# A change to a kernel

A Trainium2 kernel in Tile. Each change is traced through the code before it is run; then its result is given, and at the end why.

## The inputs

From the reference program:

~~~python
kernel_name = 'mk_perceiver_d4_seqx_r4_0a58b2'
~~~

The reference program's inputs, by name, type and shape:

~~~text
x: float32 [1, 128, 256]
ctx_768: float32 [1, 12544, 192]
mask_BxS2_bf1: bool [1, 12544]
L0_xattn_Wq: float32 [256, 256]
L0_xattn_Wk: float32 [192, 256]
L0_xattn_Wv: float32 [192, 256]
L0_xattn_Wo: float32 [256, 256]
L0_attn_W_qkv: float32 [768, 256]
L0_attn_b_qkv: float32 [768]
L0_attn_W_out: float32 [256, 256]
L0_attn_b_out: float32 [256]
L0_attn_W_gate: float32 [256, 256]
L0_attn_b_gate: float32 [256]
L0_attn_scale_gain: float32 [11, 16]
L0_attn_W_qscale: float32 [11, 16]
L0_attn_identity_bypass: float32 [16]
L0_ffn_gate_w: float32 [8, 256]
L0_ffn_w_gate: float32 [8, 1024, 256]
L0_ffn_w_up: float32 [8, 1024, 256]
L0_ffn_w_down: float32 [8, 256, 1024]
L1_xattn_Wq: float32 [256, 256]
L1_xattn_bq: float32 [256]
L1_xattn_Wk: float32 [192, 256]
L1_xattn_bk: float32 [256]
L1_xattn_Wv: float32 [192, 256]
L1_xattn_bv: float32 [256]
L1_xattn_Wo: float32 [256, 256]
L1_xattn_bo: float32 [256]
L1_attn_w_qkv: float32 [256, 768]
L1_attn_wo: float32 [256, 256]
L1_attn_lambda_q1: float32 [16]
L1_attn_lambda_q2: float32 [16]
L1_attn_lambda_k1: float32 [16]
L1_attn_lambda_k2: float32 [16]
L1_attn_norm_w: float32 [16, 16]
L1_ffn_router_w: float32 [8, 256]
L1_ffn_w1: float32 [8, 1024, 256]
L1_ffn_b1: float32 [8, 1024]
L1_ffn_w2: float32 [8, 256, 1024]
L1_ffn_b2: float32 [8, 256]
L2_xattn_Wq: float32 [256, 256]
L2_xattn_bq: float32 [256]
L2_xattn_Wk: float32 [192, 256]
L2_xattn_bk: float32 [256]
L2_xattn_Wv: float32 [192, 256]
L2_xattn_bv: float32 [256]
L2_xattn_Wo: float32 [256, 256]
L2_xattn_bo: float32 [256]
L2_attn_wq: float32 [256, 256]
L2_attn_wk: float32 [256, 256]
L2_attn_wv: float32 [256, 256]
L2_attn_wo: float32 [256, 256]
L2_ffn_Ws: float32 [256, 8]
L2_ffn_bs: float32 [8]
L2_ffn_W1: float32 [8, 256, 1024]
L2_ffn_b1: float32 [8, 1024]
L2_ffn_W2: float32 [8, 1024, 256]
L2_ffn_b2: float32 [8, 256]
L3_xattn_Wq: float32 [256, 1024]
L3_xattn_Wk: float32 [192, 1024]
L3_xattn_Wv: float32 [192, 1024]
L3_xattn_Wo: float32 [1024, 256]
L3_xattn_bo: float32 [256]
L3_xattn_q_down: float32 [256, 32]
L3_xattn_q_up: float32 [32, 1024]
L3_xattn_q_alpha: float32 [1]
L3_xattn_k_down: float32 [192, 32]
L3_xattn_k_up: float32 [32, 1024]
L3_xattn_k_alpha: float32 [1]
L3_xattn_v_down: float32 [192, 32]
L3_xattn_v_up: float32 [32, 1024]
L3_xattn_v_alpha: float32 [1]
L3_xattn_o_down: float32 [1024, 32]
L3_xattn_o_up: float32 [32, 256]
L3_xattn_o_alpha: float32 [1]
L3_xattn_Wk_ipa: float32 [192, 1024]
L3_xattn_Wv_ipa: float32 [192, 1024]
L3_attn_w_q: float32 [16, 64, 256]
L3_attn_w_k: float32 [16, 64, 256]
L3_attn_w_v: float32 [16, 64, 256]
L3_attn_w_o: float32 [1024, 256]
L3_ffn_Wg: float32 [256, 8]
L3_ffn_W1: float32 [8, 256, 1024]
L3_ffn_b1: float32 [8, 1024]
L3_ffn_W2: float32 [8, 1024, 256]
L3_ffn_b2: float32 [8, 256]
L3_ffn_Ws1: float32 [256, 1024]
L3_ffn_bs1: float32 [1024]
L3_ffn_Ws2: float32 [1024, 256]
L3_ffn_bs2: float32 [256]
~~~

## The kernel

This version passes the check below. Parts that the changes do not touch are left out, as marked.

~~~python
import math
from contextlib import ExitStack, contextmanager
import numpy as np
import concourse.bacc as bacc
import concourse.bass as bass
import concourse.tile as tile
from concourse import mybir
from concourse.bass_utils import run_bass_kernel_spmd
from concourse.masks import make_identity
F32 = mybir.dt.float32
BF16 = mybir.dt.bfloat16
U32 = mybir.dt.uint32
U8 = mybir.dt.uint8
AF = mybir.ActivationFunctionType
ALU = mybir.AluOpType
AX = mybir.AxisListType
PSUM = bass.MemoryType.PSUM
P = 128
D = 256
CD = 192
CB = CD - P
H = 16
S2 = 12544
SB = 512
HB = SB // 2
NSB = -(-S2 // SB)
EARLY = 8
PAIRS = [list(range(b, min(b + 2, NSB))) for b in range(0, NSB, 2)]
GROUPS3 = 8
N_IPA = 4
NE = 8
FF = 1024
RANK = 32
N_SCALES = 11
D4 = [0.4829629131445341, 0.8365163037378079, 0.2241438680420134, -0.1294095225512604]
LAMBDA_INIT = 0.8
CLAMP = 10000.0
NEG = -1.0e30
def bc(ap, axis, n):
    ap = ap.unsqueeze(axis)
    shape = list(ap.shape)
    shape[axis] = n
    return ap.to_broadcast(shape)
class Keys:
# ... lines 45 to 51 stand in the diff
        return [(i, slice(i * CB, i * CB + CB)) for i in range(2) if S2 - b * SB > i * HB]
    def lay(self, pool):
        self.net.queue = self.nc.sync
        self.rest = {}
        for i in range(EARLY, NSB):
            k = pool.tile([P, SB], F32, tag=f"kT{i}", name="kT", bufs=1)
            v = pool.tile([P, 4 * 8 * 17], F32, tag=f"v{i}", name="v", bufs=1)
            self.rest[i] = (k, v)
            self.net.ones_in(v)
    def slot(self, b):
        return self.net.first[b] if b < EARLY else self.rest[b]
    def kT(self, b):
        return self.slot(b)[0]
    def v(self, b):
# ... lines 66 to 99 stand in the diff
            self.nc.scalar.copy(to, p)
        else:
            self.nc.scalar.activation(to, p, AF.Identity, bias=self.bias[:, g : g + 1])
    def keep_values(self, g, b, p):
# ... lines 104 to 134 stand in the diff
            self.values_into(p, g, low, blocks)
        for j, b in enumerate(blocks):
            self.keep_values(g, b, p[:, : len(self.halves(b)), j * HB : (j + 1) * HB])
class KeysInTurn(Keys):
    def __init__(self, net, wk, wv):
        self.net, self.nc, self.wk, self.wv = net, net.nc, wk, wv
        self.context = net.context((GROUPS3 + 1) * NSB, 2)
        self.first = {}
    def copied(self, to, p, blocks):
        n = len(self.halves(blocks[-1]))
        to = to.rearrange("p j i x -> p i j x")[:, :n, : len(blocks)]
        self.nc.scalar.copy(to, p.rearrange("p i (j x) -> p i j x", j=2)[:, :n, : len(blocks)])
    def early(self):
        for i, t in enumerate(self.net.first_whole):
            blocks = PAIRS[i]
            p = self.net.early_pair()
            for low in range(2):
                self.keys_into(p, 0, low, blocks)
            k = t[:, : 2 * SB].rearrange("p (j i x) -> p j i x", j=2, i=2)
            self.copied(k, p, blocks)
            self.first[i] = k
class Net:
    def __init__(self, tc, d, ctx):
        self.tc, self.nc, self.d, self.ctx = tc, tc.nc, d, ctx
        pool = lambda name, bufs, **kw: ctx.enter_context(tc.tile_pool(name=name, bufs=bufs, **kw))
        self.cp = pool("const", 1)
        self.wsp = pool("wsmall", 4)
        self.rowp = pool("rows", 2)
        self.xp = pool("xres", 2)
        self.ap = pool("act", 2)
        self.sp = pool("stat", 4)
        self.ahead = pool("ahead", 1)
        self.broad = pool("broad", 1)
        self.banks = ExitStack()
        self.turn = 0
        self.queue = self.nc.sync
    @contextmanager
    def in_order(self, *engines):
        traced = self.nc.cur_bb.bb.instructions
        n = len(traced)
        yield
        before = {}
        info = mybir.DependencyInfo(mybir.DependencyClass.NoSync, mybir.DependencyReason.DATA)
        for ins in traced[n:]:
            if ins.engine in engines:
                if ins.engine in before:
                    self.tc.add_manual_dep(ins, before[ins.engine].name, info, reason="in order")
                before[ins.engine] = ins
    def psum(self, **pools):
        self.banks.close()
        self.banks = ExitStack()
        for name, bufs in pools.items():
            setattr(self, name, self.banks.enter_context(self.tc.tile_pool(name=name, bufs=bufs, space=PSUM)))
    def singles(self):
        self.psum(ptr=2, pacc=2, pps=4)
    def singles_and_early(self):
        self.psum(ptr=2, pacc=1, pps=3, pkv=1)
    def ps(self):
        return self.pps.tile([P, 512], F32, tag="ps", name="ps")
    def pair(self):
        return self.ppr.tile([P, 2, SB], F32, tag="pair", name="pair")
    def values_pair(self):
        return self.pv.tile([P, 2, SB], F32, tag="v", name="v")
    def early_pair(self):
        return self.pkv.tile([P, 2, SB], F32, tag="kv", name="kv")
    def tr(self):
        return self.ptr.tile([P, 4, P], F32, tag="tr", name="tr")
    def acc(self):
        return self.pacc.tile([P, 512], F32, tag="acc", name="acc")
    def stat(self, n=H, tag=None):
        return self.sp.tile([P, n], F32, tag=tag or f"st{n}", name=f"st{n}")
    def mm(self, out, pairs):
        n = len(pairs)
        for i, (lhsT, rhs) in enumerate(pairs):
            self.nc.tensor.matmul(out, lhsT, rhs, start=(i == 0), stop=(i == n - 1))
    def evac(self, out, in_):
        self.turn ^= 1
        if self.turn:
            self.nc.vector.tensor_copy(out, in_)
        else:
# ... lines 215 to 237 left out
    def load_kv(self, src, n, name, pool=None):
# ... lines 239 to 244 left out
        for i in range(2):
            self.nc.sync.dma_start(v[i * CB : (i + 1) * CB, 1, :], src[P:])
# ... lines 247 to 287 left out
    def context(self, until, ahead=1):
        nc, d = self.nc, self.d
        made = []
        def get(k):
            while len(made) <= k + ahead and len(made) < until:
                b = len(made) % NSB
                n = min(SB, S2 - b * SB)
                a = self.ahead.tile([P, SB], F32, tag="ctxA", name="ctxA", bufs=4)
                self.queue.dma_start(a[:, :n], d["ctxA"][:, b * SB : b * SB + n])
                c = self.ahead.tile([P, HB], F32, tag="ctxB", name="ctxB", bufs=4)
                self.queue.dma_start(c, d["ctxB"][b])
                made.append((a, c))
            return made[k]
        return get
# ... lines 302 to 372 left out
    def first_slots(self):
        self.first, self.first_whole = [], []
        for i in range(EARLY):
            t = self.ahead.tile([P, SB + 4 * 8 * 17], F32, tag=f"kv{i}", name="kv", bufs=1)
            self.ones_in(t[:, SB:])
            self.first.append((t[:, :SB], t[:, SB:]))
            self.first_whole.append(t)
    def attend_twice(self, o, qz, keys, masked=False, clip=None, between=None):
# ... lines 381 to 384 left out
        self.singles_and_early()
    def attend_twice_in(self, pool, o, qz, keys, masked, clip, between):
        nc, d = self.nc, self.d
        tiles = [slice(32 * t, 32 * t + 32) for t in range(4)]
        wide = pool.tile([P, 2, 4, 32], F32, tag="wide", name="wide", bufs=1)
        nc.gpsimd.memset(wide, 0.0)
        rows = []
        if masked:
            rows8 = [pool.tile([P, SB], U8, tag=f"mask{i}", name="mask", bufs=1) for i in range(3)]
            for r in rows8:
                nc.gpsimd.memset(r, 1)
        def mask_rows(g, b):
            src = d["mask"].rearrange("c p -> (c p)")[b * SB : min(S2, b * SB + SB)].unsqueeze(0)
            n = src.shape[-1]
            to = rows8[b % 3]
            nc.sync.dma_start(to[0:P:32, :n], src.to_broadcast([4, n]))
            row = pool.tile([P, SB], BF16, tag="row", name="row", bufs=3)
            nc.gpsimd.tensor_scalar(row[:, :n], to[:, :n], 0.0, 1.0, ALU.is_gt, ALU.subtract)
            nc.gpsimd.tensor_scalar(row[:, :n], row[:, :n], self.bar, None, ALU.mult)
            return row
        def highest(g, b, s, half, parts):
            n = min(SB, S2 - b * SB)
            x = self.pair()
            for i in range(2):
                r = tiles[2 * half + i]
                if masked:
                    nc.tensor.matmul(x[:, i, :n], self.ones16[r, :], rows[-1][r, :n], start=True, stop=False)
                nc.tensor.matmul(x[:, i, :n], qz[r, g, s, :], keys.kT(b)[r, :n], start=not masked, stop=True)
            nc.vector.tensor_reduce(parts[:, s, 2 * half : 2 * half + 2, b], x[:, :, :n], AX.X, ALU.max)
        def lowered(parts):
            neg = self.stat(8, "neg8").rearrange("p (s t) -> p s t", s=2)
            nc.vector.tensor_reduce(neg, parts, AX.X, ALU.max, negate=True)
            if clip is not None:
                self.ts(neg, neg, -clip, clip, ALU.max, ALU.min)
            short = self.sp.tile([P, 2, 4], BF16, tag="short", name="short")
            for j in range(2):
                nc.vector.tensor_copy(short, neg)
                nc.vector.tensor_copy(wide[:, :, :, j], short)
                self.tt(neg, neg, wide[:, :, :, j], ALU.subtract)
            nc.vector.tensor_copy(wide[:, :, :, 2], neg)
            p = self.pair()
            for s in range(2):
                nc.tensor.transpose(p[:, 0, s * P : s * P + P], wide[:, s].rearrange("p t e -> p (t e)"), self.ident)
            m = pool.tile([P, 2, HB], BF16, tag="low", name="low", bufs=1)
            nc.vector.tensor_copy(m, bc(p[:, 0, :HB], 1, 2))
            return m.rearrange("p c n -> p (c n)")
        def weights(g, c, half, m, floor):
            x = self.pair()
            for i in range(2):
                r = tiles[2 * half + i]
                nc.tensor.matmul(x[:, i, :], self.ones16[r, :], m[r, :], start=True, stop=False, skip_group_check=True)
            kT = keys.kT(c // 4)
            for j in range(2):
                k = slice((c % 4 + j) * P, (c % 4 + j + 1) * P)
                for i in range(2):
                    r = tiles[2 * half + i]
                    q = qz[r, g].rearrange("p s q -> p (s q)")
                    at = x[:, i, j * HB : (j + 1) * HB]
                    nc.tensor.matmul(at, kT[r, k], q, start=False, stop=True, skip_group_check=True)
            e = pool.tile([P, 2, 2, 2, P], F32, tag="e", name="e", bufs=4 if clip is None else 6)
            to = e.rearrange("p i j s q -> p i (j s q)")
            if masked:
                for j in range(2):
                    part = slice(j * HB, (j + 1) * HB)
                    nc.scalar.activation(to[:, :, part], x[:, :, part], AF.Exp, bias=self.mask_col[:, c + j : c + j + 1])
            elif floor is None:
                nc.scalar.activation(to, x, AF.Exp)
            else:
                self.stt(to, x, 0.0, floor[half], ALU.min, ALU.max)
                nc.scalar.activation(to, to, AF.Exp)
            return e
        def weighted(g, c, es, acc):
            v = keys.v(c // 4)
            for j in range(2):
                for s in range(2):
                    for t in range(4):
                        nc.tensor.matmul(
                            acc[32 * t : 32 * t + 17, s, :P], v[:, c % 4 + j, 2 * t + s, :], es[t // 2][:, t % 2, j, s, :],
                            start=c + j == 0, stop=c + j == S2 // P - 1,
                        )
# ... lines 465 to 472 stand in the diff
                if masked:
                    rows.append(mask_rows(g, b))
                for s in range(2):
                    for half in range(2):
                        highest(g, b, s, half, parts)
                    for step in steps[2 * b + s]:
                        keys.project(g, *step)
                if between is not None and g == 0 and b == 3:
                    between[0]()
            keys.project_values(g, [NSB - 3, NSB - 2])
            keys.project_values(g, [NSB - 1])
            if between is not None:
                between[1][g][0](self.pair)
            m = lowered(parts)
            if between is not None:
                between[1][g][1]()
            floor = None
            if clip is not None:
                floor = []
                for half in range(2):
                    x = self.pair()
                    for i in range(2):
                        r = tiles[2 * half + i]
                        nc.tensor.matmul(x[:, i, :], self.ones16[r, :], m[r, :], start=True, stop=True)
                    floor.append(pool.tile([P, 2, SB], F32, tag=f"floor{half}", name="floor", bufs=1))
                    self.ts(floor[half], x, -clip, None, ALU.add)
            acc = self.pair()
            nc.vector.memset(acc[:, :, :P], 0.0)
            made = []
            for c in range(0, S2 // P, 2):
                made.append((g, c, [weights(g, c, half, m, floor) for half in range(2)], acc))
                if len(made) > (1 if clip is None else 2):
# ... lines 505 to 512 stand in the diff
            nc.vector.tensor_copy(oT, acc[:, :, :P])
            p = self.pair()
            for s in range(2):
                nc.tensor.transpose(p[:, 0, s * P : s * P + P], oT[:, s, :], self.ident)
            new = p[:, 0, :HB].rearrange("p (s t e) -> p s t e", s=2, t=4)
            r = self.stat(8, "r8").rearrange("p (s t) -> p s t", s=2)
            nc.vector.reciprocal(r.unsqueeze(3), new[:, :, :, 16:17])
            to = o[:, g * P : g * P + P].rearrange("p (t s e) -> p s t e", s=2, e=16)
            for s in range(2):
                self.tt(to[:, s], new[:, s, :, :16], bc(r[:, s], 2, 16), ALU.mult)
    def attend_once(self, o, qz, keys, n_keys):
        self.psum(ppr=1, pv=1, psc=1, pacc=1, pps=1)
        with self.tc.tile_pool(name="once", bufs=2) as pool:
            self.queue = self.nc.sync
            self.attend_once_in(pool, o, qz, keys, n_keys)
        self.singles_and_early()
    def attend_once_in(self, pool, o, qz, keys, n_keys):
        nc, nb, own = self.nc, len(PAIRS), 19
        tiles = [slice(64 * t, 64 * t + 64) for t in range(2)]
        size = lambda b: min(SB, S2 - b * SB)
        kept = [pool.tile([P, 2, SB], F32, tag=f"kept{i}", name="kept", bufs=1) for i in range(own)]
        kept += [t[:, : 2 * SB].rearrange("p (t k) -> p t k", t=2) for t in self.first_whole]
        top = pool.tile([P, 2, SB], F32, tag="top", name="top", bufs=1)
        sums = pool.tile([P, 2, SB], F32, tag="sums", name="sums", bufs=1)
        last_tokens = dict(zip((3, 6), self.l3_ipa(pool, o, qz)))
        k_of, v_of, low_of, accs = dict(keys.first), {}, {}, {}
        def scores(g, b):
            return kept[(g * NSB + b) % len(kept)]
        def valid(b):
            n = size(b)
            if b < NSB - 1:
                return [(slice(0, P), slice(0, n))]
            return [(slice(0, P), slice(0, n - P)), (slice(0, n_keys % P), slice(n - P, n))]
        def scored(i, j):
            g, b = i // nb, PAIRS[i % nb][j]
            n, kT = size(b), k_of[i][:, j].rearrange("p i x -> p (i x)")
            x = self.values_pair() if g == 0 and j else self.psc.tile([P, 2, SB], F32, tag="sc", name="sc")
            for c in range(0, n, P):
                for t, r in enumerate(tiles):
                    nc.tensor.matmul(x[:, t, c : c + P], kT[r, c : c + P], qz[r, g, :], start=True, stop=True)
            to = scores(g, b)
            nc.scalar.copy(to[:, :, :n], x[:, :, :n])
            for r, c in valid(b):
                if b == 0:
                    nc.vector.tensor_copy(top[r, :, c], to[r, :, c])
                else:
                    self.tt(top[r, :, c], top[r, :, c], to[r, :, c], ALU.max)
        def less(i):
            g = i // nb
            for b in PAIRS[i % nb]:
                n, e = size(b), scores(g, b)
                by_chunk = e[:, :, :n].rearrange("p t (c q) -> p t c q", q=P)
                self.tt(by_chunk, by_chunk, bc(low_of[g], 2, n // P), ALU.add)
        def weights(i):
            for b in PAIRS[i % nb]:
                n, e = size(b), scores(i // nb, b)
                nc.scalar.activation(e[:, :, :n], e[:, :, :n], AF.Exp)
        def summed(i):
            for b in PAIRS[i % nb]:
                e = scores(i // nb, b)
                for r, c in valid(b):
                    if b == 0:
                        nc.vector.tensor_copy(sums[r, :, c], e[r, :, c])
                    else:
                        self.tt(sums[r, :, c], sums[r, :, c], e[r, :, c], ALU.add)
        def weighted(i):
            g = i // nb
            if i % nb == 0:
                accs[g] = self.acc()
            for j, b in enumerate(PAIRS[i % nb]):
                e = scores(g, b)
                v = v_of[i][:, j].rearrange("p i x -> p (i x)")
                for c in range(0, size(b), P):
                    last = b * SB + c + P == S2
                    kc = n_keys % P if last else P
                    for t, r in enumerate(tiles):
                        at = slice(c + 64 * t, c + 64 * t + 64)
                        nc.tensor.matmul(accs[g][r, :P], v[:kc, at], e[:kc, t, c : c + P], start=b + c == 0, stop=last)
        def highest(g):
            over = pool.tile([P, 2, P], F32, tag="over", name="over", bufs=1)
# ... lines 593 to 600 left out
            def lowered():
# ... lines 602 to 604 left out
                low_of[g] = pool.tile([P, 2, P], F32, tag="low", name="low", bufs=1)
                nc.vector.tensor_copy(low_of[g], p[:, : 2 * P].rearrange("p (t q) -> p t q", t=2))
            return turned, lowered
        def result(g):
# ... lines 609 to 612 left out
            def added():
# ... lines 614 to 621 left out
                to = o[:, g * P : (g + 1) * P].rearrange("p (t e) -> p t e", t=2)
                self.tt(to, to, new, ALU.add)
# ... lines 624 to 626 left out
        def step(s):
            nonlocal found, added
            turn, blocks = s // nb, PAIRS[s % nb]
# ... lines 630 to 636 left out
            if s < n and s not in k_of:
                k = self.pair()
                keys.keys_into(k, turn, 0, blocks)
# ... lines 640 to 642 left out
            if new is not None:
                v = self.values_pair()
                keys.values_into(v, turn - 1, 0, blocks, turn=turn)
# ... lines 646 to 661 left out
            if k is not None:
                keys.keys_into(k, turn, 1, blocks)
                k_of[s] = pool.tile([P, 2, 2, HB], F32, tag="kT", name="kT", bufs=2)
                keys.copied(k_of[s], k, blocks)
            if v is not None:
                keys.values_into(v, turn - 1, 1, blocks, turn=turn)
                v_of[new] = pool.tile([P, 2, 2, HB], F32, tag="v", name="v", bufs=2)
                keys.copied(v_of[new], v, blocks)
# ... lines 670 to 690 left out
    def l0_xattn(self, x):
        nc, d = self.nc, self.d
        with self.tc.tile_pool(name="x0", bufs=2) as pool:
            wq = self.load_w(d["L0_xattn_Wq"], 2, D, "wq")
            wk = self.load_kv(d["L0_xattn_Wk"], D, "wk", self.lw)
            keys = Keys(self, wk, None, 2)
            keys.context(0)
            keys.wv = self.load_kv(d["L0_xattn_Wv"], D, "wv", self.lw)
# ... lines 699 to 711 left out
    def keys_biased(self, name, guarded):
        nc, d = self.nc, self.d
        wk = self.load_kv(d[f"{name}_Wk"], D, "wk", self.lw)
        wv = self.load_kv(d[f"{name}_Wv"], D, "wv", self.lw)
        bk = self.load_column(d[f"{name}_bk"], self.lw, "bk")
        sums = self.lw.tile([P, SB + HB], F32, tag="sums", name="sums", bufs=1) if guarded else None
        keys = Keys(self, wk, wv, 2, bk, sums)
# ... lines 719 to 721 left out
    def xattn_biased(self, x, name, guarded, keys):
        nc, d = self.nc, self.d
        with self.tc.tile_pool(name=name, bufs=2) as pool:
# ... lines 725 to 731 left out
            for g in range(2):
                c = slice(g * P, (g + 1) * P)
# ... lines 734 to 742 left out
            if guarded:
                bk = self.load_row(d[f"{name}_bk"], D)
                with self.tc.tile_pool(name="guard", bufs=1) as own:
                    bad, mean = self.nan_guard(own, keys.sums, xT, wq, bq, keys.wk, keys.wv, bk, bv)
                    nc.vector.copy_predicated(o, bad.bitcast(U32), mean)
            return self.project_out(x, o, wo, [(self.ones[:1, :], bo)])
    def nan_guard(self, pool, totals, xT, wq, bq, wk, wv, bk, bv):
        nc = self.nc
        sums = self.stat(2)
# ... lines 752 to 762 left out
        self.mm(p[:, :D], [(wide[:, k, :], wk[:, k, :]) for k in range(2)] + [(many, bk)])
# ... lines 764 to 774 left out
        self.mm(p[:, :D], [(wide[:, k, :], wv[:, k, :]) for k in range(2)])
# ... lines 776 to 778 left out
    def prepare_l3(self, pool):
# ... lines 780 to 784 left out
        def add_low(i, k, down, up, w):
# ... lines 786 to 792 left out
            def sums():
                for c, p in enumerate(made):
# ... lines 795 to 797 left out
        def load():
            for j, name in enumerate("qkvo"):
# ... lines 800 to 811 left out
    def last_tokens_l3(self, pool):
        nc, d, own = self.nc, self.d, self.broad
        dims, n = H * 64, N_IPA
        end = S2 - (NSB - 1) * SB
        half = (end - 1) // HB
        rows = [slice(0, P), slice(half * CB, (half + 1) * CB)]
# ... lines 818 to 821 left out
        def load():
# ... lines 823 to 825 left out
            nc.sync.dma_start(ctxB, d["ctxB"][NSB - 1][:, end - n - half * HB : end - half * HB])
            given.extend([ctxA, ctxB[rows[1], :]])
            given.append(self.load_kv(d["L3_xattn_Wk_ipa"], dims, "wi", pool))
            parts.extend([(keys, keys_kept), (values, values_kept)])
# ... lines 830 to 841 left out
        def values(bank_pair):
            p = bank_pair()
            for h in range(2):
                c = slice(h * 512, (h + 1) * 512)
# ... lines 846 to 856 left out
        keys = KeysInTurn(self, *self.w3)
# ... lines 858 to 860 left out
    def l3_xattn(self, x, keys):
        nc, d = self.nc, self.d
        dims, rate = H * 64, self.rate
        with self.tc.tile_pool(name="x3", bufs=2) as pool:
# ... lines 865 to 867 left out
            with self.large_weights() as self.wp:
# ... lines 869 to 871 left out
                low = pool.tile([RANK, P], F32, tag="low", name="low", bufs=1)
                self.ts(low, p[:RANK, :P], rate[:RANK, 0:1], None, ALU.mult)
# ... lines 874 to 877 left out
                at = lambda g: (ps[g // 4][:, g % 4 * P : (g % 4 + 1) * P], slice(g * P, (g + 1) * P))
                for g in range(8):
                    p, c = at(g)
                    for k in range(2):
                        mm(p, wq[:, k, c], xT[:, k, :], start=g % 4 + k == 0, stop=False)
                for g in range(8):
                    p, c = at(g)
                    mm(p, qu[:, 0, c], low, start=False, stop=True)
                for i, p in enumerate(ps):
                    self.ts(qz[:, 4 * i : 4 * i + 4, :], p.rearrange("p (g q) -> p g q", g=4), 0.125, None, ALU.mult)
            self.attend_once(o, qz, keys, S2 - N_IPA)
            with self.tc.tile_pool(name="out3", bufs=1) as last, self.large_weights() as self.wp:
# ... lines 890 to 897 left out
                low = last.tile([RANK, P], F32, tag="low", name="low")
                self.ts(low, p[:RANK, :P], rate[:RANK, 3:4], None, ALU.mult)
                p = self.ps()
                self.mm(
                    p[:, :D],
                    [(oT[:, c, :], wo[:, c, :]) for c in range(8)] + [(self.ones[:1, :], bo), (low, ou[:RANK, :D])],
                )
                return self.residual(x, p[:, :D])
    def l3_ipa(self, pool, o, qz):
# ... lines 907 to 909 left out
        def weights():
            p = self.pair()
            for t in range(2):
                s = slice(t * 64, t * 64 + 64)
# ... lines 914 to 917 left out
        def mean():
            p = self.pair()
# ... lines 920 to 922 left out
            p = self.pair()
# ... lines 924 to 927 left out
    def l0_attn(self, x):
        nc, d = self.nc, self.d
        with self.tc.tile_pool(name="a0", bufs=2) as pool:
# ... lines 931 to 946 left out
            for c in (slice(0, 512), slice(512, 768)):
# ... lines 948 to 962 left out
            blocks = pool.tile([P, 8, N_SCALES], F32, tag="blocks", name="blocks", bufs=1)
            self.tt(blocks, bc(wqs, 1, 8), bc(self.m16, 2, N_SCALES), ALU.mult)
            p = self.ps()
            w = 8 * N_SCALES
            for k in range(2):
                c = slice(k * w, (k + 1) * w)
                self.mm(p[:, c], [(qT[:, k, :], blocks.rearrange("p h s -> p (h s)")), (self.ones[:1, :], prior[:, c])])
# ... lines 970 to 972 left out
            for j in range(N_SCALES):
                for tau, coef in enumerate(D4):
# ... lines 975 to 979 left out
            for n, (shift, parts) in enumerate(sorted(terms.items())):
# ... lines 981 to 1003 left out
        per = max(1, 4 // hpg)
        for g in range(0, ng, per):
            keys = pool.tile([P, per, hpg, P], F32, tag="keys", name="keys")
# ... lines 1007 to 1043 left out
    def l1_attn(self, x):
        nc, d = self.nc, self.d
        with self.tc.tile_pool(name="a1", bufs=2) as pool:
# ... lines 1047 to 1057 left out
            for i, t in ((0, qT), (2, kT)):
                for g in range(2):
                    p = self.ps()
                    c = slice((i + g) * P, (i + g + 1) * P)
# ... lines 1062 to 1090 left out
    def l2_attn(self, x):
        nc, d = self.nc, self.d
        with self.tc.tile_pool(name="a2", bufs=2) as pool:
            w = [self.load_w(d[f"L2_attn_{k}T"], 2, D, k) for k in ("wq", "wk", "wv", "wo")]
# ... lines 1095 to 1119 left out
    def l3_attn(self, x):
        nc, d = self.nc, self.d
        dims = H * 64
        with self.tc.tile_pool(name="a3", bufs=2) as pool:
# ... lines 1124 to 1130 left out
            for name in ("w_q", "w_k"):
                w = self.load_w(d[f"L3_attn_{name}T"], 2, dims, name)
                t = pool.tile([P, 8, P], F32, tag=name, name=name, bufs=1)
                for g in range(0, 8, 4):
                    p = self.ps()
                    for i in range(4):
                        c = slice((g + i) * P, (g + i + 1) * P)
# ... lines 1138 to 1180 left out
        before = pool.tile([P, NE, NE], F32, tag="before", name="before", bufs=1)
# ... lines 1182 to 1185 left out
        more = pool.tile([P, NE, NE], F32, tag="more", name="more", bufs=1)
        same = pool.tile([P, NE, NE], F32, tag="same", name="same", bufs=1)
# ... lines 1188 to 1201 left out
    def experts(self, pool, x, xT, jobs):
        nc = self.nc
        sums = [x]
        def hidden(job):
# ... lines 1206 to 1211 left out
            for a in range(0, 8, 4):
                ps = []
                for w in (w1, wu):
# ... lines 1215 to 1217 left out
                    for i in range(4):
                        c = slice((a + i) * P, (a + i + 1) * P)
# ... lines 1220 to 1258 left out
    def experts_with_places(self, pool, x, xn, probs, k, act, jobs, b1=None, b2=None):
        nc, n = self.nc, 32
        tiles = [slice(t * n, t * n + n) for t in range(4)]
# ... lines 1262 to 1283 left out
        def mm(out, a, b, first, last):
            nc.tensor.matmul(out, a, b, start=first, stop=last, skip_group_check=True)
        def hidden(e):
# ... lines 1287 to 1292 left out
            for i, w in enumerate(ws):
                for c in range(2):
                    for t, r in enumerate(tiles):
                        cols = slice(t * quarter, (t + 1) * quarter)
                        mm(p[r, i, :], taken[:, c, e * n : e * n + n], w[:, c, cols], i + c == 0, c == 1 and b1 is None)
                if b1 is not None:
                    for t, r in enumerate(tiles):
# ... lines 1300 to 1316 left out
        def output(e, h, w2):
# ... lines 1318 to 1323 left out
            for i in range(2):
                for q, r in enumerate(tiles):
                    mm(p[r, :D], hT[:, i, r], w2[:, 2 * q + i, :], i == 0, i == 1 and (q > 0 or b2 is None))
            if b2 is not None:
                mm(p[tiles[0], :D], self.one_of[:, e, :], b2, False, True)
# ... lines 1329 to 1428 left out
def layout(inputs):
    a = {k: np.asarray(v) for k, v in inputs.items()}
    given = {"x": a["x"][0], "mask": a["mask_BxS2_bf1"].view(np.uint8).reshape(S2 // P, P)}
    ctx = np.zeros((CD, NSB * SB), np.float32)
    ctx[:, :S2] = a["ctx_768"][0].T
    given["ctxA"] = ctx[:P, :S2]
    given["ctxB"] = ctx[P:].reshape(CB, NSB, 2, HB).transpose(1, 2, 0, 3).reshape(NSB, P, HB)
# ... lines 1436 to 1463 left out
def program(given):
# ... lines 1465 to 1467 left out
    with tile.TileContext(nc) as tc, ExitStack() as ctx:
        Net(tc, d, ctx).run(out)
# ... lines 1470 to 1475 left out
~~~

## The check

Each version is built for the chip and then run in the instruction-level simulator with its race detector on. The run must end, and the outputs must be finite and agree with the reference within bounds. A version can fail by a data race, a semaphore race, a deadlock, NaN or inf, wrong values, a read of memory that it has not written, or a refusal by the build. The simulator fills memory that was never written with NaN and refuses most reads of bytes that still belong to an earlier tile. Tile gives a tile its slot at its first write; tiles of one tag take their slots in the order in which the code first writes them, while other ready work may be reordered; a deadlock over slots is found when the kernel is built.

## Change 1, to the kernel above

~~~diff
--- before.py
+++ after.py
@@ -45,7 +45,7 @@
     def __init__(self, net, wk, wv, groups, bias=None, sums=None):
         self.net, self.nc, self.wk, self.wv, self.bias, self.sums = net, net.nc, wk, wv, bias, sums
         self.context = net.context(groups * NSB)
-        self.started, self.done, self.rest = {}, 0, None
+        self.done, self.rest = 0, None
         if sums is not None:
             self.nc.gpsimd.memset(sums, 0.0)
     def halves(self, b):
@@ -66,34 +66,40 @@
         return self.slot(b)[1].rearrange("p (c h e) -> p c h e", c=4, h=8)
     def early(self, n=EARLY):
         for b in range(n):
-            for low in range(2):
-                self.project(0, b, low)
+            self.project(0, b)
     def add_up(self, g, b):
         if g == 0 and self.sums is not None:
             a, c = self.context(b)
             n = HB * len(self.halves(b))
             self.nc.gpsimd.tensor_tensor(self.sums[:, :n], self.sums[:, :n], a[:, :n], ALU.add)
             self.nc.gpsimd.tensor_tensor(self.sums[:, SB:], self.sums[:, SB:], c, ALU.add)
+    def rounds(self, b, low):
+        upper, lower = slice(0, CB), slice(CB, P)
+        if len(self.halves(b)) == 1:
+            return [[(upper, 0)]] if low else [[(slice(0, P), 0)]]
+        straight = [(upper, 0), (lower, 1)]
+        return [straight] if low else [[(upper, 1), (lower, 0)], straight]
     def mm(self, out, a, b, low, start):
         self.nc.tensor.matmul(out, a, b, start=start and not low, stop=low == 1, skip_group_check=True)
     def keys_into(self, p, g, low, blocks, turn=None):
         cols = slice(g * P, g * P + P)
-        for j, b in enumerate(blocks):
-            ctx = self.context((g if turn is None else turn) * NSB + b)[low]
-            for i, r in self.halves(b):
-                r = r if low else slice(0, P)
-                keys = ctx[r, :HB] if low else ctx[:, i * HB : (i + 1) * HB]
-                self.mm(p[:, i, j * HB : (j + 1) * HB], self.wk[r, low, cols], keys, low, j == 0)
+        for n, tiles in enumerate(self.rounds(blocks[0], low)):
+            for j, b in enumerate(blocks):
+                ctx = self.context((g if turn is None else turn) * NSB + b)[low]
+                for r, i in tiles:
+                    keys = ctx[r, :HB] if low else ctx[r, i * HB : (i + 1) * HB]
+                    self.mm(p[:, i, j * HB : (j + 1) * HB], self.wk[r, low, cols], keys, low, n + j == 0)
     def values_into(self, p, g, low, blocks, first=0, turn=None):
         cols = slice(g * P, g * P + P)
-        for j, b in enumerate(blocks):
-            ctx = self.context((g if turn is None else turn) * NSB + b)[low]
-            for c in range(2):
-                for i, r in self.halves(b):
+        for n, tiles in enumerate(self.rounds(blocks[0], low)):
+            for j, b in enumerate(blocks):
+                ctx = self.context((g if turn is None else turn) * NSB + b)[low]
+                for c in range(2):
                     at = first + (2 * j + c) * P
-                    r = r if low else slice(0, P)
-                    k = c * P if low else i * HB + c * P
-                    self.mm(p[:, i, at : at + P], ctx[r, k : k + P], self.wv[r, low, cols], low, first + j + c == 0)
+                    for r, i in tiles:
+                        k = c * P if low else i * HB + c * P
+                        start = first + n + j + c == 0
+                        self.mm(p[:, i, at : at + P], ctx[r, k : k + P], self.wv[r, low, cols], low, start)
     def keep_keys(self, g, b, p):
         to = self.kT(b).rearrange("p (i k) -> p i k", i=2)[:, : p.shape[1]]
         if self.bias is None:
@@ -104,31 +110,29 @@
         to = self.v(b).rearrange("p (i c) h e -> p i (c h) e", i=2)[:, : p.shape[1], :, :16]
         self.nc.scalar.copy(to, p.rearrange("p i (h e) -> p i h e", e=16))
     def steps(self, g):
-        todo = [(b, low, b < NSB - 3) for b in range(2, NSB) for low in range(2) if g * NSB + b >= self.done]
+        todo = [(b, b < NSB - 3) for b in range(2, NSB) if g * NSB + b >= self.done]
         n, at, out = len(todo), 0, []
         for t in range(2 * NSB):
             to = min(n, -(-n * (t + 1) // (2 * NSB - 4)))
-            while to < n and 2 * todo[to][0] + todo[to][1] <= t + 4:
+            while to < n and 2 * todo[to][0] <= t + 3:
                 to += 1
             out.append(todo[at:to])
             at = to
         return out
-    def project(self, g, b, low, values=True):
+    def project(self, g, b, values=True):
         if g * NSB + b < self.done:
             return
-        if not low:
-            self.add_up(g, b)
-            self.started[g, b] = self.net.early_pair() if self.rest is None else self.net.pair()
-        p = self.started[g, b]
-        self.keys_into(p, g, low, [b])
+        self.add_up(g, b)
+        p = self.net.early_pair() if self.rest is None else self.net.pair()
+        for low in range(2):
+            self.keys_into(p, g, low, [b])
+            if values:
+                self.values_into(p, g, low, [b], HB)
+        n = len(self.halves(b))
+        self.keep_keys(g, b, p[:, :n, :HB])
         if values:
-            self.values_into(p, g, low, [b], HB)
-        if low:
-            n = len(self.halves(b))
-            self.keep_keys(g, b, p[:, :n, :HB])
-            if values:
-                self.keep_values(g, b, p[:, :n, HB:])
-            self.done = g * NSB + b + 1
+            self.keep_values(g, b, p[:, :n, HB:])
+        self.done = g * NSB + b + 1
     def project_values(self, g, blocks):
         p = self.net.pair()
         for low in range(2):
@@ -465,8 +469,7 @@
         for g in range(2):
             if g == 0:
                 for b in range(2):
-                    for low in range(2):
-                        keys.project(g, b, low)
+                    keys.project(g, b)
             parts = pool.tile([P, 2, 4, NSB], F32, tag="parts", name="parts", bufs=1)
             steps = keys.steps(g)
             for b in range(NSB):
@@ -505,8 +508,7 @@
                     weighted(*made.pop(0))
             if g == 0:
                 for b in range(2):
-                    for low in range(2):
-                        keys.project(1, b, low)
+                    keys.project(1, b)
             for step in made:
                 weighted(*step)
             oT = pool.tile([P, 2, P], F32, tag="oT", name="oT", bufs=1)
~~~

### Trace

1. The hunks, in order.
- `__init__`: drops `self.started`.
- `early`: one `project(0, b)` per block.
- New `rounds(b, low)`: lists of (partition slice, bank index) over `upper` = 0:64 and `lower` = 64:128.
- `keys_into`, `values_into`: the `low == 0` contraction over 128 rows becomes two 64-row matmuls per bank of the pair tile `p` ([128, 2, 512] fp32, bank `i`). The tiles come from `rounds(blocks[0], low)`; the start flags now include `n`.
- `steps`: one entry per block; the bound becomes `2 * b <= t + 3`.
- `project`: both `low` passes and the copies in one call.
- `attend_twice_in`: two call sites follow the new signature.

2. Constants. NSB = ceil(12544 / 512) = 25. Block 24 holds 12544 − 12288 = 256 tokens; `halves(24)` tests 256 > 0 (true) and 256 > 256 (false), so one half. CB = 64. PAIRS = [0,1], …, [22,23], [24].

3. Does `rounds(blocks[0], …)` ever serve a list that mixes a full block with block 24? Callers: `project` passes `[b]`; `project_values` gets `[NSB - 3, NSB - 2]` = [22, 23] and `[NSB - 1]` = [24]; `early` and `step` pass PAIRS entries, where 24 is alone. No list mixes them, so the unwritten columns 256:512 of block 24's `ctxA` tile stay unread: its `low == 0` round is `(slice(0, P), 0)`, columns 0:256.

4. Arithmetic of `keys_into`, full block, `low == 0`. Round 0: (upper, bank 1) reads `ctx[0:64, 256:512]` with `wk[0:64, 0]`; (lower, bank 0) reads `ctx[64:128, 0:256]` with `wk[64:128, 0]`. Round 1: (upper, bank 0), (lower, bank 1). Each bank receives both row halves of its own token columns. For `low == 1`, `straight` equals the old `halves`. Both operands share `r`, so start partitions agree at 0 or 64. The sums match the reference contraction over 192 rows.

5. Start flags. With two blocks: n=0, j=0 starts bank 1 and bank 0, once each, at columns 0:256. The Trainium skill, PSUM — Partial Sum Buffer, states that such a matmul clears the written-bits of the whole bank on the quadrants written, here all four. n=0, j=1 finds columns 256:512 clear and overwrites; n=1 accumulates. In `project`, `first = HB` makes `first + n + j + c == 0` false; the values at columns 256:384 and 384:512 overwrite in round 0, since the keys' start cleared the bank, and add in round 1. In `project_values`, `first = 0`: start only at n=j=c=0, once per bank. The flags give correct sums if the writes do not overlap in time.

6. `steps`, layer with `done` = 8 assumed from `early(n=EARLY)` (the argument at the call is left out). todo = b 8..24, n = 17, `to` = ceil(17(t+1)/46). Block b must be projected by step t = 2b − 1, before `highest(g, b, 0, …)`. The while loop takes b once 2b <= t + 3, i.e. by t = 2b − 3. For b = 2 with `done` = 2: t = 1, after `highest(g, 0, 1, …)`, ahead of b = 2. For b = 24: t = 45, where ceil(n·46/46) = n as well. Entries are `(b, values)`, matching `project(g, *step)`. For g = 1, `done` = 27 after `project(1, 1)`, and 25 + 2 >= 27 keeps b = 2. Every key block is traced before its read.

7. Slots. `project` now writes and releases its pair tile in one call instead of holding it across `highest` calls, so fewer "pair" tiles are live. `pkv` has one slot; each `early_pair` is copied out before the next. The context ring has `bufs=4`. `keys_into` with two blocks revisits block j=0 in round 1 while j=1 and its prefetch are live: `ahead=2` gives k..k+3, four tiles. The old code already needed block k again for `low == 1` only through its `ctxB` tile, but `values_into` at `low == 0` re-read `ctxA` of k after `keys_into` had fetched k+3; k+4 is first requested in the next step, after all reads of k are traced. Four slots suffice.

8. The neighbours on TensorE. Issue sequence for `keys_into(p, g, 0, [b])`, first trip b = 0:
- M1: rows 0:64 → bank 1, columns 0:256, start
- M2: rows 64:128 → bank 0, columns 0:256, start
- M3: rows 0:64 → bank 0, columns 0:256, accumulate
- M4: rows 64:128 → bank 1, columns 0:256, accumulate

M2 and M3 are adjacent, lie in different row tiles of the same 64-row mode, and write the same bytes of bank 0 on all 128 partitions. M1 and M4 do the same in bank 1, two instructions apart.

9. What orders M2 against M3? No semaphore or drain is traced between them in `keys_into` or `mm`. Tile gives two TensorE instructions queue order only, which does not suffice across row tiles. The Trainium skill, TensorE: Matmul & The Clock Gate, states that matmuls start and end in program order, but that those in different row groups run concurrently, starting a few nanoseconds apart. M3 therefore streams its 256 columns while M2 still writes. The PSUM page cited in step 5 states that different row tiles may not access one bank at the same time, that software has to synchronise them, and that such a pair raises the collision error. `skip_group_check=True` concerns the group flags and adds no order.

10. Was this pair present before? The old `low == 0` used `slice(0, P)`, the full array, and `low == 1` bound rows 0:64 to bank 0 and rows 64:128 to bank 1 throughout. No bank saw two different 64-row tiles. The crossed first round `[(upper, 1), (lower, 0)]` followed by `straight` is what brings both tiles to each bank.

11. Other trips. With values in `project`: round 1 of the keys ends with (lower, bank 1), and `values_into` opens with (upper, bank 1) at columns 256:384, adjacent again, same bank, other columns, which still collides. Inside `values_into`, round 0 ends with (lower, bank 0) and round 1 opens with (upper, bank 0). A middle block such as b = 12 repeats this. Two-block calls end round 0 with (lower, bank 0, j=1) and open round 1 with (upper, bank 0, j=0). Only block 24 is free of it, using the full array and then `upper` on bank 0.

12. Weighing. Indices, start flags, schedule bounds and slots close (steps 3 to 7). The one fault is the unordered pair of row-tile writes into one PSUM bank, met at the first projection of block 0 and present in the instruction stream on every schedule. Wrong sums would follow only from that overlap. The forecast is a PSUM bank conflict reported as a data race; a refusal at build for the same pair is the lesser possibility.

Verdict before the run: it fails with a data race (chance of passing: 14 in 100).

### Result

The version failed with a data race.

~~~text
PsumBankConflict: PSUM bank conflict (core 0): PE WRITE(kv_174) and the earlier PE WRITE(kv_174) both use PSUM bank 5, partitions 0-31, and nothing orders them: the earlier instruction is PE instruction #2 and engine PE is only synchronized with PE instructions through #0. PSUM collision: two Tensor Engine matmuls from different row tiles (stationary operands at SBUF partitions 64 and 0, tiling mode 64x128) write the same PSUM bank quadrant (partitions 0-127 and 0-127) without ordering. The PE array runs different row tiles of one tiling mode concurrently; on trn2 this is NRT error 1004 (PSUM_COLLISION) at 4 or more fp32 columns per matmul and silently wrong sums at 1-2 columns.
Prior Instruction I-176 :  PE Matmult out=[dt.float32@kv_174_set:[[1024, 128], [1, 256]]] in=[dt.float32@ctxA_147_set+32768:[[512, 64], [1, 256]], dt.float32@wk_143_set+32768:[[512, 64], [1, 128]]] start_tensor_calc=True stop_tensor_calc=False tile_size=(64, 128) tile_position=(64, 0) 
Current Instruction I-177 :  PE Matmult out=[dt.float32@kv_174_set:[[1024, 128], [1, 256]]] in=[dt.float32@ctxA_147_set:[[512, 64], [1, 256]], dt.float32@wk_143_set:[[512, 64], [1, 128]]] start_tensor_calc=False stop_tensor_calc=False tile_size=(64, 128) tile_position=(0, 0) 
~~~

## Why change 1 failed

Another version passed the same check. Against the failing version:

~~~diff
--- before.py
+++ after.py
@@ -73,33 +73,26 @@
             n = HB * len(self.halves(b))
             self.nc.gpsimd.tensor_tensor(self.sums[:, :n], self.sums[:, :n], a[:, :n], ALU.add)
             self.nc.gpsimd.tensor_tensor(self.sums[:, SB:], self.sums[:, SB:], c, ALU.add)
-    def rounds(self, b, low):
-        upper, lower = slice(0, CB), slice(CB, P)
-        if len(self.halves(b)) == 1:
-            return [[(upper, 0)]] if low else [[(slice(0, P), 0)]]
-        straight = [(upper, 0), (lower, 1)]
-        return [straight] if low else [[(upper, 1), (lower, 0)], straight]
     def mm(self, out, a, b, low, start):
         self.nc.tensor.matmul(out, a, b, start=start and not low, stop=low == 1, skip_group_check=True)
     def keys_into(self, p, g, low, blocks, turn=None):
         cols = slice(g * P, g * P + P)
-        for n, tiles in enumerate(self.rounds(blocks[0], low)):
-            for j, b in enumerate(blocks):
-                ctx = self.context((g if turn is None else turn) * NSB + b)[low]
-                for r, i in tiles:
-                    keys = ctx[r, :HB] if low else ctx[r, i * HB : (i + 1) * HB]
-                    self.mm(p[:, i, j * HB : (j + 1) * HB], self.wk[r, low, cols], keys, low, n + j == 0)
+        for j, b in enumerate(blocks):
+            ctx = self.context((g if turn is None else turn) * NSB + b)[low]
+            for i, r in self.halves(b):
+                r = r if low else slice(0, P)
+                keys = ctx[r, :HB] if low else ctx[:, i * HB : (i + 1) * HB]
+                self.mm(p[:, i, j * HB : (j + 1) * HB], self.wk[r, low, cols], keys, low, j == 0)
     def values_into(self, p, g, low, blocks, first=0, turn=None):
         cols = slice(g * P, g * P + P)
-        for n, tiles in enumerate(self.rounds(blocks[0], low)):
-            for j, b in enumerate(blocks):
-                ctx = self.context((g if turn is None else turn) * NSB + b)[low]
-                for c in range(2):
+        for j, b in enumerate(blocks):
+            ctx = self.context((g if turn is None else turn) * NSB + b)[low]
+            for c in range(2):
+                for i, r in self.halves(b):
                     at = first + (2 * j + c) * P
-                    for r, i in tiles:
-                        k = c * P if low else i * HB + c * P
-                        start = first + n + j + c == 0
-                        self.mm(p[:, i, at : at + P], ctx[r, k : k + P], self.wv[r, low, cols], low, start)
+                    r = r if low else slice(0, P)
+                    k = c * P if low else i * HB + c * P
+                    self.mm(p[:, i, at : at + P], ctx[r, k : k + P], self.wv[r, low, cols], low, first + j + c == 0)
     def keep_keys(self, g, b, p):
         to = self.kT(b).rearrange("p (i k) -> p i k", i=2)[:, : p.shape[1]]
         if self.bias is None:
~~~

The fault is the return of `rounds` for `low == 0`: `[[(upper, 1), (lower, 0)], straight]`. For one full block `keys_into` issues rows 0:64 into bank 1, rows 64:128 into bank 0, rows 0:64 into bank 0, rows 64:128 into bank 1. The message names the second and third: I-176 (`tile_position=(64, 0)`, start set, operands at offset 32768 = 64 × 512) and I-177 (`tile_position=(0, 0)`, accumulating), both on columns 0:256 of `kv_174`, an `early_pair` tile. They have queue order only.

The deciding rule stands in the message and in the Trainium skill, PSUM — Partial Sum Buffer: different row tiles of one tiling mode must not write one bank and quadrant unsynchronised.

The repair deletes `rounds` and restores `r = r if low else slice(0, P)` in `keys_into` and `values_into`. The first pass then uses the full array. The 64-row matmuls of `low == 1` remain, but `halves` binds rows 0:64 to bank 0 and rows 64:128 to bank 1, so no bank of the tile meets both row tiles. This cures the fault, and the further pairs of step 11 vanish with `rounds`.

A chip would be harmed too: that page reports error 1004 from 4 fp32 columns per matmul, and these write 256 (not run on a chip).

The trace in hindsight. Steps 8 and 9 decided it: M2 and M3 are I-176 and I-177. Step 8 has one false count: M1 and M4 are not "two instructions apart" but three, with M2 and M3 between them.

The result settles step 12's doubt: the build accepted the kernel and the simulator reported the pair. The passing version keeps the new `steps` and `project`, which supports step 6 in the simulator only. The crossed sums and start flags of steps 4 and 5 were not run to a result.

Step 6 assumed `done` = 8 from a left-out call. Its t = 1 for b = 2 and t = 45 for b = 24 are only the latest bounds, not the steps taken: with `done` = 2, n = 23 and ceil(23/46) = 1 already takes b = 2 at t = 0, and b = 24 is taken at t = 44 (t = 43 for n = 17). The conclusion of the step stands. Step 7's claim on when k+4 is first requested rested on left-out lines of `step`.

To carry over. When a change splits a 128-row contraction into 64-row matmuls, list for each PSUM bank which row tiles write it. Two row tiles of one tiling mode on the same bank and quadrant with only queue order between them collide, even when the sums and start flags are right.
